# A change to a kernel

A Trainium2 kernel in Tile for eight cores. Each change is traced through the code before it is run; then its result is given, and at the end why.

## The inputs

From the reference program:

~~~python
kernel_name = 'mk_seq_preln_d1_jaxref_r4_edf942'
_drawn_inputs = setup_float32
def setup_float32(seed: int=0):
    np.random.seed(seed)
    _w = jnp.asarray
    def _L0_attn_setup():
        import jax, jax.numpy as jnp
        import numpy as np
        import math
        B, S, D = (8, 512, 256)
        def _trunc_normal(key, shape, fan_in, fan_out):
            std = math.sqrt(2.0 / (fan_in + fan_out))
            return jax.random.truncated_normal(key, -3.0, 3.0, shape, jnp.float32) * std
        key = jax.random.key(0)
        kx, kq, kk, kv, ko = jax.random.split(key, 5)
        return {'in_features': jax.random.normal(kx, (B, S, D), jnp.float32), 'Wq': _trunc_normal(kq, (D, D), D, D), 'Wk': _trunc_normal(kk, (D, D), D, D), 'Wv': _trunc_normal(kv, (D, D), D, D), 'Wo': _trunc_normal(ko, (D, D), D, D)}
    _L0_attn_in = _L0_attn_setup()
    def _L0_ffn_setup():
        import jax, jax.numpy as jnp
        import numpy as np
        E = 8
        D = 256
        H = 512
        TOP_K = 2
        key = jax.random.key(0)
        k_x, k_g, k_w1, k_w2 = jax.random.split(key, 4)
        B, S = (4, 512)
        inp = {'input': jax.random.normal(k_x, (B, S, D), dtype=jnp.float32), 'Wg': jax.random.normal(k_g, (D, E), dtype=jnp.float32) * 0.02, 'W1': jax.random.normal(k_w1, (E, D, H), dtype=jnp.float32) * 0.02, 'b1': jnp.zeros((E, H), dtype=jnp.float32), 'W2': jax.random.normal(k_w2, (E, H, D), dtype=jnp.float32) * 0.02, 'b2': jnp.zeros((E, D), dtype=jnp.float32)}
        return inp
    _L0_ffn_in = _L0_ffn_setup()
    _d = {'L0_attn_in_features': _L0_attn_in['in_features'], 'L0_attn_Wq': _L0_attn_in['Wq'], 'L0_attn_Wk': _L0_attn_in['Wk'], 'L0_attn_Wv': _L0_attn_in['Wv'], 'L0_attn_Wo': _L0_attn_in['Wo'], 'L0_ffn_Wg': _L0_ffn_in['Wg'], 'L0_ffn_W1': _L0_ffn_in['W1'], 'L0_ffn_b1': _L0_ffn_in['b1'], 'L0_ffn_W2': _L0_ffn_in['W2'], 'L0_ffn_b2': _L0_ffn_in['b2']}
    _x0 = _d['L0_attn_in_features']
    _d['L0_attn_in_features'] = jax.random.normal(jax.random.fold_in(jax.random.key(0), 1), (1, 4096, 256), dtype=_x0.dtype)
    del _x0
    return _d
def setup_float32(seed=0):
    import zlib
    import numpy as np
    out = dict(_drawn_inputs(seed))
    spreads = {'L0_ffn_b1': (0.0, 0.365), 'L0_ffn_b2': (0.0, 0.1)}
    factors = {}
    for name, (base, spread) in spreads.items():
        noise = np.random.default_rng([zlib.crc32(name.encode()), seed]).standard_normal(out[name].shape)
        drawn = base * np.exp(spread * noise) if base else spread * noise
        out[name] = jnp.asarray(drawn.astype(out[name].dtype))
    for name, factor in factors.items():
        out[name] = (out[name] * factor).astype(out[name].dtype)
    return out
def setup_inputs():
    return {k: jnp.asarray(v).astype(jnp.bfloat16) for k, v in setup_float32(0).items()}
~~~

## The kernel

This version passes the check below. Parts that the changes do not touch are left out, as marked.

~~~python
import contextlib
import ml_dtypes
import numpy as np
import concourse.bass as bass
import concourse.tile as tile
from concourse import bass_isa, mybir
from concourse.replica_groups import get_cc_xor_peer_info
BF = mybir.dt.bfloat16
F32 = mybir.dt.float32
I32 = mybir.dt.int32
U32 = mybir.dt.uint32
ACT = mybir.ActivationFunctionType
ALU = mybir.AluOpType
AX = mybir.AxisListType
EPS = 1e-5
SCALE = 1.0 / 16.0
CAP = 56
BOUND = 70.0
def input_shard_spec():
    return {}
def kernel(tc, ins, outs):
    nc = tc.nc
    x = ins["L0_attn_in_features"][0]
    out = outs[0][0]
    pid = nc.sync.partition_id()
# ... lines 26 to 38 left out
    st = contextlib.ExitStack()
    with st:
        const = st.enter_context(tc.sbuf_pool(name="const", bufs=1))
# ... lines 42 to 44 left out
        ps_o = st.enter_context(tc.psum_pool(name="ps_o", bufs=1))
        ps_t = st.enter_context(tc.psum_pool(name="ps_t", bufs=3))
        xq = const.tile([128, 4, 256], BF, name="xq")
# ... lines 48 to 50 left out
        EN = mybir.EngineType
# ... lines 52 to 55 left out
        epst = const.tile([128, 1], F32, name="epst")
        nc.vector.memset(epst[:], EPS)
        nc.scalar.preload_act_table_set("natural_log_exp_and_others")
        cb = const.tile([128, 128 + 128 + CAP + 8], BF, name="cb")
        nc.scalar.dma_start(out=cb[:], in_=cb_tab[:, :])
        wts = {n: const.tile([128, 2, 256], BF, name=n) for n in ("Wq", "Wk", "Wv", "Wo")}
        def load_w(eng, n):
            eng.dma_start(out=wts[n][:], in_=ins["L0_attn_" + n].rearrange("(t p) d -> p t d", p=128))
        load_w(nc.scalar, "Wq")
        load_w(nc.scalar, "Wk")
        mask = const.tile([128, 16], BF, name="mask")
        nc.sync.dma_start(out=mask[:], in_=mask_tab[bass.ds(pid, 1), :, :].rearrange("o p i -> (o p) i"))
        ident = cb[:, 0:128]
        upper = cb[:, 128:256]
        iota_c = cb[:, 256:256 + CAP]
        iota8 = cb[:, 256 + CAP:264 + CAP]
        wg = const.tile([128, 2, 8], BF, name="wg")
        nc.sync.dma_start(out=wg[:], in_=ins["L0_ffn_Wg"].rearrange("(t p) e -> p t e", p=128))
        b1r = const.tile([32, 128], BF, name="b1r")
        nc.sync.dma_start(out=b1r[:], in_=ins["L0_ffn_b1"].rearrange("e (t p) -> (e t) p", p=128))
        load_w(nc.sync, "Wv")
        load_w(nc.sync, "Wo")
        w1 = const.tile([128, 8, 2, 512], BF, name="w1")
        w2 = const.tile([128, 8, 4, 256], BF, name="w2")
        w1v = ins["L0_ffn_W1"].rearrange("e (t p) h -> p e t h", p=128)
        w2v = ins["L0_ffn_W2"].rearrange("e (t p) d -> p e t d", p=128)
        xnq = [const.tile([128, 256], BF, name="xnq%d" % j) for j in range(4)]
        xnqT = [const.tile([128, 16, 2, 8], BF, name="xnqT%d" % j) for j in range(4)]
        vn = [const.tile([128, 8, 256], BF, name="vn%d" % j) for j in range(4)]
        xnT = [const.tile([128, 8, 256], BF, name="xnT%d" % j) for j in range(4)]
        qT = [const.tile([128, 2, 256], BF, name="qT%d" % h) for h in range(2)]
        res = [const.tile([128, 256], BF, name="res%d" % j) for j in range(4)]
        late = [const.tile([128, 8, 256], BF, name="late%d" % j) for j in range(4)]
        flags = const.tile([1, 8, 8], F32, name="flags")
        every = [const.tile([128, 8, 256], BF, name="every%d" % j) for j in range(4)]
        cc = st.enter_context(tc.collective(replica_groups=[list(range(8))], shared_outs=[v[:] for v in vn + xnT + every + late + [flags]], sems=17))
        def rsqrt(y, v, n):
            ve = work.tile([128, n], F32, name="nv%d" % n)
            nc.scalar.activation(ve[:], v, ACT.Ln, bias=epst[:])
            nc.scalar.activation(y, ve[:], ACT.Exp, scale=-0.5)
        def ln(dst, src, js):
            n = len(js)
            stats = work.tile([128, n, 6], F32, name="stats%d" % n)
            mv = work.tile([128, n, 2], F32, name="mv%d" % n)
            rstd = work.tile([128, n], F32, name="rstd%d" % n)
            for i, j in enumerate(js):
                nc.vector.bn_stats(out=stats[:, i, :], in_=src(j))
                nc.vector.bn_aggr(out=mv[:, i, :], in_=stats[:, i, :])
            rsqrt(rstd[:], mv[:, :, 1], n)
            for i, j in enumerate(js):
                nc.vector.tensor_scalar(out=dst(j), in0=src(j), scalar1=mv[:, i, 0:1], scalar2=rstd[:, i:i + 1], op0=ALU.subtract, op1=ALU.mult)
        warm = const.tile([128, 512], BF, name="warm")
        nc.vector.memset(warm[:], 0.0)
        pw = ps_s.tile([128, 512], F32, name="pw", tag="s")
        def warm_up(n):
            for _ in range(n):
                nc.tensor.matmul(pw[:], lhsT=warm[:, 0:128], rhs=warm[:], start=True, stop=True)
        warm_up(6)
        stats = const.tile([128, 4, 6], F32, name="statsq")
        mv = const.tile([128, 4, 2], F32, name="mvq")
        std = const.tile([128, 4], F32, name="stdq")
        rstd = const.tile([128, 4], F32, name="rstdq")
        M = const.tile([128, 2, 256], BF, name="M")
        def stat(j):
            nc.vector.bn_stats(out=stats[:, j, :], in_=xq[:, j, :])
        def aggr(j):
            nc.vector.bn_aggr(out=mv[:, j, :], in_=stats[:, j, :])
        def root(js):
            nc.scalar.activation(std[:, js], mv[:, js, 1], ACT.Ln, bias=epst[:])
            nc.scalar.activation(rstd[:, js], std[:, js], ACT.Exp, scale=-0.5)
        def norm(j):
            nc.vector.tensor_scalar(out=xnq[j][:], in0=xq[:, j, :], scalar1=mv[:, j, 0:1], scalar2=rstd[:, j:j + 1], op0=ALU.subtract, op1=ALU.mult)
        def turn(j):
            pt = ps_t.tile([128, 2, 128], BF, name="ptq", tag="t")
            for a in range(2):
                nc.tensor.transpose(pt[:, a, :], xnq[j][:, 128 * a:128 * a + 128], ident)
            nc.vector.tensor_copy(xnqT[j][:].rearrange("p b k a -> p k a b"), pt[:].rearrange("p k (a b) -> p k a b", b=16))
            nc.vector.memset(xnq[j][:, 255:256], 1.0)
        def send_keys(j):
            inc = cc.remote_dma_broadcast_einops(xnT[j][:], xnqT[j][:].rearrange("p b k a -> p (b k a)"), remote_sem=cc.sems[j], repeat="R p f -> S p R f")
            cc.wait_inc(cc.sems[j], inc, acquire=[xnT[j][:]])
            inc = cc.remote_dma_broadcast_einops(
                vn[j][:], xnq[j][:], remote_sem=cc.sems[4 + j], repeat="R (a b) d -> S (R b) a d", sizes=dict(a=8, b=16)
            )
            cc.wait_inc(cc.sems[4 + j], inc, acquire=[vn[j][:]])
        def query(j):
            pt = ps_t.tile([128, 2, 128], F32, name="ptq2", tag="t")
            for a in range(2):
                for k in range(2):
                    nc.tensor.matmul(pt[:, a, :], lhsT=M[:, k, 128 * a:128 * a + 128], rhs=xnqT[j][:, :, k, :].rearrange("p b a -> p a b"), start=(k == 0), stop=(k == 1))
            nc.scalar.copy(qT[j // 2][:, :, 128 * (j % 2):128 * (j % 2) + 128], pt[:])
        pm_ = ps_t.tile([128, 2, 256], F32, name="pm_", tag="t")
        for a in range(2):
            for k in range(2):
                nc.tensor.matmul(pm_[:, a, :], lhsT=wts["Wq"][:, k, 128 * a:128 * a + 128], rhs=wts["Wk"][:, k, :], start=(k == 0), stop=(k == 1))
        warm_up(3)
        stat(0)
        aggr(0)
        root(slice(0, 1))
        stat(1)
        aggr(1)
        root(slice(1, 2))
        nc.scalar.copy(M[:], pm_[:])
        for j in (0, 1):
            norm(j)
        for j in (0, 1):
            turn(j)
            send_keys(j)
        query(0)
        query(1)
        stat(2)
        stat(3)
        aggr(2)
        aggr(3)
        root(slice(2, 4))
        warm_up(5)
        norm(2)
        norm(3)
        wvl = const.tile([128, 2, 1], F32, name="wvl")
        wvd = const.tile([128, 2, 256], BF, name="wvd")
        Wov = const.tile([128, 2, 257], BF, name="Wov")
        WoT = const.tile([128, 2, 256], BF, name="WoT")
        b1t = const.tile([128, 32], F32, name="b1t")
        nb1 = const.tile([128, 32], F32, name="nb1")
        def make_wov0():
            ptw = ps_t.tile([128, 2, 256], BF, name="ptw", tag="t")
            for a in range(2):
                for b in range(2):
                    nc.tensor.transpose(ptw[:, a, 128 * b:128 * b + 128], wts["Wo"][:, b, 128 * a:128 * a + 128], ident)
            nc.vector.tensor_copy(WoT[:], ptw[:])
        def make_wov1():
            pt = ps_t.tile([128, 2, 256], F32, name="ptv", tag="t")
            for a in range(2):
                for k in range(2):
                    nc.tensor.matmul(pt[:, a, :], lhsT=wvd[:, k, 128 * a:128 * a + 128], rhs=WoT[:, k, :], start=(k == 0), stop=(k == 1))
            nc.vector.tensor_copy(Wov[:, :, 0:256], pt[:])
            nc.gpsimd.memset(Wov[:, 0, 256:257], 0.0)
            nc.gpsimd.tensor_copy(Wov[:, 1, 256:257], ident[:, 127:128])
            ptb = ps_t.tile([128, 32], BF, name="ptb", tag="t")
            nc.tensor.transpose(ptb[:], b1r[:], ident[:32, :32])
            nc.vector.tensor_copy(b1t[:], ptb[:])
            nc.gpsimd.tensor_scalar(out=nb1[:], in0=b1t[:], scalar1=-1.0, scalar2=None, op0=ALU.mult)
        ones = const.tile([128, 128], BF, name="ones")
        nc.gpsimd.memset(ones[:], 1.0)
        over = const.tile([128, 36], BF, name="over")
        flag = const.tile([1, 8], F32, name="flag")
        flagf = const.tile([1, 8], F32, name="flagf")
        flagi = const.tile([1, 1], I32, name="flagi")
        def check_queries(h):
            qsq = work.tile([128, 2, 256], BF, name="qsq")
            nc.gpsimd.tensor_tensor(out=qsq[:], in0=qT[h][:], in1=qT[h][:], op=ALU.mult)
            yield
            pn = ps_t.tile([128, 2], F32, name="pn", tag="t")
            for t in range(2):
                for k in range(2):
                    nc.tensor.matmul(pn[:, t:t + 1], lhsT=qsq[:, k, 128 * t:128 * t + 128], rhs=ones[:, 0:1], start=(k == 0), stop=(k == 1))
            nc.vector.tensor_scalar(out=over[:, 2 * h:2 * h + 2], in0=pn[:], scalar1=BOUND * BOUND, scalar2=None, op0=ALU.is_gt)
            yield
        def send_flags():
            pf = ps_t.tile([128, 36], F32, name="pf", tag="t")
            nc.tensor.matmul(pf[:], lhsT=ones[:], rhs=over[:], start=True, stop=True)
            nc.vector.reduce_max(flag[:, 0:1], pf[0:1, :], axis=AX.X)
            nc.gpsimd.tensor_copy(flag[:, 1:8], flag[:, 0:1].to_broadcast([1, 7]))
            inc = cc.remote_dma_broadcast_einops(flags[:], flag[:], remote_sem=cc.sems[12], repeat="R p f -> S p R f")
            cc.wait_inc(cc.sems[12], inc, acquire=[flags[:]])
        def read_flags():
            nc.gpsimd.tensor_tensor(out=flagf[:, 0:4], in0=flags[:, 0:4, 0], in1=flags[:, 4:8, 0], op=ALU.add)
            nc.gpsimd.tensor_tensor(out=flagf[:, 4:6], in0=flagf[:, 0:2], in1=flagf[:, 2:4], op=ALU.add)
            nc.gpsimd.tensor_tensor(out=flagf[:, 6:7], in0=flagf[:, 4:5], in1=flagf[:, 5:6], op=ALU.add)
            nc.gpsimd.tensor_scalar(out=flagi[:], in0=flagf[:, 6:7], scalar1=0.0, scalar2=None, op0=ALU.is_gt)
        OT = [const.tile([128, 2, 256], BF, name="OT%d" % h) for h in range(2)]
        o = {}
        marks = {}
        def qk(h, g):
            c0 = max(0, 16 * (g - 16 * h))
            diag = g >= 16 * h
            if g == 0:
                o[h] = [ps_o.tile([128, 256], F32, name="oacc%d" % d, tag="o%d" % d) for d in range(2)]
            s = ps_s.tile([128, 2, 256], F32, name="s")
            for gi in range(2):
                a, b = divmod(g + gi, 8)
                for k in range(2):
                    mm = nc.tensor.matmul(s[:, gi, c0:], lhsT=xnT[a][:].rearrange("p r (b f) -> p (r b) f", f=16)[:, :, 8 * k + b], rhs=qT[h][:, k, c0:], start=(k == 0), stop=(k == 1))
                    marks.setdefault((h, g), mm)
            pT = ptp.tile([128, 2, 256], BF, name="pT")
            nc.scalar.activation(pT[:, :, c0:], s[:, :, c0:], ACT.Exp, scale=SCALE)
            if diag:
                for gi in range(2):
                    cs = c0 + 16 * gi
                    with tc.high_priority() if h == 1 else contextlib.nullcontext():
                        nc.vector.tensor_mul(pT[:, gi, cs:cs + 16], pT[:, gi, cs:cs + 16], mask[:])
            return pT
        def pv(h, g, pT):
            c0 = max(0, 16 * (g - 16 * h))
            diag = g >= 16 * h
            last = 14
            for gi in range(2):
                cs = c0 + (16 * gi if diag else 0)
                for d in range(2):
                    nc.tensor.matmul(o[h][d][:, cs:], lhsT=vn[(g + gi) // 8][:, (g + gi) % 8, 128 * d:128 * d + 128], rhs=pT[:, gi, cs:], start=(g + gi == 0), stop=(g == last and gi == 1))
            if g == last and h == 0:
                finish(0)
        def finish(h):
            nc.vector.tensor_copy(OT[h][:, 0, :], o[h][0][:])
            nc.scalar.copy(OT[h][:, 1, :], o[h][1][:])
        x2 = [const.tile([128, 2, 256], F32, name="x2_%d" % h) for h in range(2)]
        xn2 = [const.tile([128, 2, 256], BF, name="xn2_%d" % h) for h in range(2)]
        G = [const.tile([128, 2, 8, CAP], BF, name="G%d" % h) for h in range(2)]
        ST = [const.tile([128, 2, 4, 128], BF, name="ST%d" % h) for h in range(2)]
        Y = const.tile([128, 4, 2, 256], BF, name="Y")
        htb = [const.tile([128, 4, 2, 64], BF, name="ht%d" % i) for i in range(8)]
        Gsb = [const.tile([128, 4, 2, 64], BF, name="Gs%d" % i) for i in range(4)]
        xg = [const.tile([128, 2, 4, 4, CAP], BF, name="xg%d" % h) for h in range(2)]
        def route_stages(h):
            v = {}
            def project(t):
                v["pj", t] = pt = ps_t.tile([128, 257], F32, name="pj", tag="t")
                for k in range(2):
                    nc.tensor.matmul(pt[:], lhsT=OT[h][:, k, 128 * t:128 * t + 128], rhs=Wov[:, k, :], start=(k == 0), stop=(k == 1))
            def residual():
                rs = work.tile([128, 2], F32, name="rs")
                for t in range(2):
                    nc.vector.reciprocal(rs[:, t:t + 1], v["pj", t][:, 256:257])
                for t in range(2):
                    nc.vector.scalar_tensor_tensor(out=x2[h][:, t, :], in0=v["pj", t][:, 0:256], scalar=rs[:, t:t + 1], in1=xq[:, 2 * h + t, :], op0=ALU.mult, op1=ALU.add)
            def stats2():
                v["stats"] = work.tile([128, 2, 6], F32, name="stats2")
                v["mv"] = work.tile([128, 2, 2], F32, name="mv2")
                for t in range(2):
                    nc.vector.bn_stats(out=v["stats"][:, t, :], in_=x2[h][:, t, :])
                for t in range(2):
                    nc.vector.bn_aggr(out=v["mv"][:, t, :], in_=v["stats"][:, t, :])
                v["rstd"] = work.tile([128, 2], F32, name="rstd2")
                rsqrt(v["rstd"][:], v["mv"][:, :, 1], 2)
            def norm2():
                for t in range(2):
                    nc.vector.tensor_scalar(out=xn2[h][:, t, :], in0=x2[h][:, t, :], scalar1=v["mv"][:, t, 0:1], scalar2=v["rstd"][:, t:t + 1], op0=ALU.subtract, op1=ALU.mult)
            def transposes():
                pt = ps_t.tile([128, 2, 2, 128], BF, name="ptx", tag="t")
                for t in range(2):
                    for k in range(2):
                        nc.tensor.transpose(pt[:, k, t, :], xn2[h][:, t, 128 * k:128 * k + 128], ident)
                v["xT"] = work.tile([128, 2, 2, 128], BF, name="xT")
                nc.vector.tensor_copy(v["xT"][:], pt[:])
            def logits():
                pl = ps_t.tile([128, 2, 8], F32, name="pl", tag="t")
                for t in range(2):
                    for k in range(2):
                        nc.tensor.matmul(pl[:, t, :], lhsT=v["xT"][:, k, t, :], rhs=wg[:, k, :], start=(k == 0), stop=(k == 1))
                lg = pl
                v["lg"] = lg
            def choose():
                lg = v["lg"]
                m8 = work.tile([128, 2, 8], F32, name="m8")
                i8 = work.tile([128, 2, 8], U32, name="i8")
# ... lines 311 to 314 left out
                oh = work.tile([128, 2, 2, 8], F32, name="oh")
# ... lines 316 to 318 left out
                mk = work.tile([128, 2, 8], BF, name="mk")
                nc.vector.tensor_add(mk[:], oh[:, :, 0, :], oh[:, :, 1, :])
                v.update(m8=m8, oh=oh, mk=mk)
            def slots():
                v["pp"] = ps_t.tile([128, 2, 8], F32, name="pp", tag="t")
                nc.tensor.matmul(v["pp"][:], lhsT=upper, rhs=v["mk"][:], start=True, stop=True)
            def place():
                pp = v["pp"]
                pm = work.tile([128, 2, 8], BF, name="pm")
                nc.vector.scalar_tensor_tensor(out=pm[:], in0=pp[:], scalar=1.0, in1=v["mk"][:], op0=ALU.add, op1=ALU.mult)
                nc.gpsimd.tensor_scalar(out=over[:, 4 + 16 * h:20 + 16 * h], in0=pm[:].rearrange("p t e -> p (t e)"), scalar1=float(CAP), scalar2=None, op0=ALU.is_gt)
                for t in range(2):
                    nc.vector.tensor_tensor(out=G[h][:, t], in0=iota_c.unsqueeze(1).to_broadcast([128, 8, CAP]), in1=pm[:, t].unsqueeze(2).to_broadcast([128, 8, CAP]), op=ALU.is_equal)
            def soft():
                m8 = v["m8"]
                dl = work.tile([128, 2], F32, name="dl")
                nc.vector.tensor_sub(dl[:], m8[:, :, 1], m8[:, :, 0])
                z = work.tile([128, 2], F32, name="z")
                nc.scalar.activation(z[:], dl[:], ACT.Exp)
                v["z"] = z
            def norm_soft():
                z = v["z"]
                s1 = work.tile([128, 2], F32, name="s1")
                s2 = work.tile([128, 2], F32, name="s2")
                nc.vector.tensor_scalar(out=s1[:], in0=z[:], scalar1=1.0, scalar2=None, op0=ALU.add)
                nc.vector.reciprocal(s1[:], s1[:])
                nc.vector.tensor_mul(s2[:], s1[:], z[:])
                v.update(s1=s1, s2=s2)
            def scores():
                oh = v["oh"]
                scb = work.tile([128, 2, 8], BF, name="scb")
                sa = work.tile([128, 2, 8], F32, name="sa")
                sb = work.tile([128, 2, 8], F32, name="sb")
# ... lines 352 to 364 left out
            def gather(t):
                for k in range(2):
                    early = h and not t
                    v["pg", t, k] = pg = (ps_t if early else ps_s).tile([128, 4, 2, CAP], F32, name="pgt" if early else "pg", tag="t" if early else "s")
                    nc.tensor.matmul(pg[:], lhsT=xn2[h][:, t, 128 * k:128 * k + 128], rhs=G[h][:, t], start=True, stop=True)
            def take(t):
                for k in range(2):
                    dst = xg[h][:, k, :, 0:4:3, :] if t == 0 else xg[h][:, k, :, 1:3, :]
                    (nc.vector.tensor_copy if k == 0 and (t or not h) else nc.scalar.copy)(dst, v["pg", t, k][:])
            def scatter(t):
                ptS = ps_t.tile([128, 4, 128], BF, name="ptS", tag="t")
                for k in range(4):
                    nc.tensor.transpose(ptS[:, k, :], v["Gs"][t][:, k].rearrange("p u c -> p (u c)"), ident)
                v["ptS", t] = ptS
            def store(t):
                nc.scalar.copy(ST[h][:, t], v["ptS", t][:])
# ... lines 381 to 392 left out
        def up(i):
            h, e = divmod(i, 8)
            k, u = divmod(e, 2)
            ht = htb[e]
            ph = ps_s.tile([128, 4, 2, CAP], F32, name="ph", tag="s")
            for m in range(4):
                for d in range(2):
                    nc.tensor.matmul(ph[:, m], lhsT=w1[:, e, d, 128 * m:128 * m + 128], rhs=xg[h][:, d, k, 2 * u:2 * u + 2, :], start=(d == 0), stop=(d == 1))
            hts[i] = ht, ph
        def relu(i):
            e = i % 8
            ht, ph = hts[i]
            nc.vector.tensor_tensor(out=ht[:, :, :, 0:CAP], in0=ph[:], in1=nb1[:, 4 * e:4 * e + 4].unsqueeze(2).unsqueeze(3).to_broadcast([128, 4, 2, CAP]), op=ALU.max)
        def b1_slots():
            for e in range(8):
                nc.gpsimd.tensor_copy(htb[e][:, :, :, CAP:CAP + 1], b1t[:, 4 * e:4 * e + 4].unsqueeze(2).unsqueeze(3).to_broadcast([128, 4, 2, 1]))
        def down(i):
            h, e = divmod(i, 8)
            k, u = divmod(e, 2)
            py = ps_t.tile([128, 256], F32, name="py", tag="t")
            for m in range(4):
                nc.tensor.matmul(py[:], lhsT=hts[i][0][:, m].rearrange("p t c -> p (t c)"), rhs=w2[:, e, m, :], start=(m == 0), stop=(m == 3))
            pys[i] = py
        def evict(i):
            k, u = divmod(i % 8, 2)
            py = pys[i]
            nc.scalar.copy(Y[0:CAP + 1, k, u, :], py[0:CAP + 1, :])
            nc.scalar.copy(Y[64:65 + CAP, k, 1 - u, :], py[64:65 + CAP, :])
        def combine(h, k):
            if k == 0:
                po[h] = [ps_o.tile([128, 256], F32, name="po%d" % t, tag="o%d" % t) for t in range(2)]
            for t in range(2):
                nc.tensor.matmul(po[h][t][:], lhsT=ST[h][:, t, k, :], rhs=Y[:, k, t, :], start=(k == 0), stop=(k == 3))
            if k == 3:
                for t in range(2):
                    nc.vector.tensor_add(res[2 * h + t][:], po[h][t][:], x2[h][:, t, :])
                if h == 0:
                    for j in range(2):
                        inc = cc.remote_dma_broadcast_einops(every[j][:], res[j][:], remote_sem=cc.sems[8 + j], repeat="R p d -> S p R d")
                        cc.wait_inc(cc.sems[8 + j], inc, acquire=[every[j][:]])
                        nc.sync.dma_start(out=ov[j], in_=every[j][:])
        def gather_rank0():
            for arm in tc.SwitchCoreId([EN.Pool, EN.SP], n=128):
                r = arm.logical % 8
                to = get_cc_xor_peer_info(arm.logical, r, node_id_4=arm.node_id_4)
                for j in (2, 3):
                    cc.remote_dma(every[j][:, r, :], res[j][:], remote_sem=cc.sems[8 + j], pid=to.peer_pid, routing_id=to.peer_routing_id, dma_engine_mask=to.peer_dma_mask)
                if r == 0:
                    for j in (2, 3):
                        inc = sum(bin(get_cc_xor_peer_info(arm.logical + q, q, node_id_4=arm.node_id_4).peer_dma_mask).count("1") for q in range(8))
                        cc.wait_inc(cc.sems[8 + j], inc, acquire=[every[j][:]])
                        nc.sync.dma_start(out=ov[j], in_=every[j][:])
        ov = out.rearrange("(j p c) d -> j p c d", p=128, c=8)
        pairs = [(0, g) for g in range(0, 16, 2)] + [(1, g) for g in (0, 2, 4, 16, 6, 18, 8, 20, 10, 22, 24, 12, 26, 28, 30, 14)]
        rA = route_stages(0)[1]
        rB = route_stages(1)[1]
        ops = dict(gather_rank0=gather_rank0, finish=finish, up=up, relu=relu, down=down, evict=evict, combine=combine, send_flags=send_flags, read_flags=read_flags)
        ops.update(("A" + n, f) for n, f in rA.items())
        ops.update(("B" + n, f) for n, f in rB.items())
        def steps_of(text):
            for one in text.replace("\n", ",").split(","):
                if one.strip():
                    n, *a = one.split()
                    yield n, *map(int, a)
        def run(text):
            for n, *a in steps_of(text):
                ops[n](*a)
        def load_experts():
            for e in range(8):
                for dd in (nc.sync.dma_start(out=w1[:, e], in_=w1v[:, e]), nc.sync.dma_start(out=w2[:, e], in_=w2v[:, e])):
                    tc.add_manual_dep(dd.ins, marks[(1, 6)].ins.name, mybir.DependencyInfo(mybir.DependencyClass.Sync, mybir.DependencyReason.DATA), reason="weights after the exchange")
        chk = [check_queries(h) for h in range(2)]
        hooks = {
            1: [lambda: query(2), lambda: query(3)], 3: [make_wov0], 5: [make_wov1], 6: [lambda: next(chk[0])], 7: [lambda: next(chk[1]), b1_slots], 11: [lambda: next(chk[0]), lambda: next(chk[1])],
            8: [lambda: run("Aproject 0, Aproject 1, Aresidual, Astats, Anorm")],
            12: [lambda: run("Atransposes")], 13: [lambda: run("Alogits, Achoose")],
            15: [lambda: run("Asoft, Aslots, Anorm_soft, Aplace, Ascores")], 16: [load_experts],
            17: [lambda: run("Agather 0, Atake 0")], 18: [lambda: run("Agather 1, Atake 1")], 22: [lambda: up(0)],
        }
        LOOK = 3
        pts = {i: qk(*pairs[i]) for i in range(LOOK)}
        for j in (2, 3):
            turn(j)
            send_keys(j)
        nc.vector.tensor_copy(wvl[:], wts["Wv"][:, :, 255:256])
        for k in range(2):
            nc.vector.tensor_scalar(out=wvd[:, k, :], in0=wts["Wv"][:, k, :], scalar1=wvl[:, k, :], scalar2=None, op0=ALU.subtract)
        for i in range(len(pairs)):
            if i + LOOK < len(pairs):
                pts[i + LOOK] = qk(*pairs[i + LOOK])
            pv(*pairs[i], pts.pop(i))
            for f in hooks.get(i, []):
                f()
# ... lines 486 to 488 left out
        tail.__enter__()
        run("""
            relu 0, finish 1, up 1, relu 1, Bproject 0, Bproject 1, Bresidual, down 0, evict 0, Ascatter 0, Astore 0
            up 2, Bstats, relu 2, down 1, evict 1, Ascatter 1, Astore 1, Bnorm
            up 3, relu 3, down 2, evict 2, Btransposes
            up 4, relu 4, combine 0 0, down 3, evict 3, Blogits, Bchoose, Bsoft
            up 5, relu 5, down 4, evict 4, Bslots, Bplace, combine 0 1
            up 6, relu 6, Bnorm_soft, Bscores, down 5, evict 5, Bgather 0, Btake 0
            up 7, Bgather 1, Btake 1, relu 7, down 6, evict 6
            up 8, relu 8, down 7, evict 7, combine 0 2
            up 9, relu 9, down 8, evict 8, combine 0 3
            up 10, relu 10, Bscatter 0, Bstore 0, down 9, evict 9, Bscatter 1, Bstore 1, send_flags
            up 11, relu 11, down 10, evict 10, combine 1 0
            up 12, relu 12, down 11, evict 11
            up 13, relu 13, down 12, evict 12, combine 1 1, read_flags
            up 14, relu 14, down 13, evict 13
            up 15, relu 15, down 14, evict 14, combine 1 2, down 15, evict 15, combine 1 3, gather_rank0
        """)
        tail.__exit__(None, None, None)
        order.__exit__(None, None, None)
        def safe_half(h, sl, sl1):
            mneg = sl1.tile([128, 16], F32, name="mneg")
            nc.vector.tensor_scalar(out=mneg[:], in0=mask[:], scalar1=1.0, scalar2=1e30, op0=ALU.subtract, op1=ALU.mult)
            mx = sl1.tile([128, 256], F32, name="mx")
            mall = sl1.tile([128, 256], F32, name="mall")
            oo = [ps_o.tile([128, 256], F32, name="so%d" % d, tag="o%d" % d) for d in range(2)]
            def masked(g):
                c0 = max(0, 16 * (g - 16 * h))
                a, b = divmod(g, 8)
                s = ps_s.tile([128, 256], F32, name="sx", tag="s")
                for k in range(2):
                    nc.tensor.matmul(s[:, c0:], lhsT=xnT[a][:].rearrange("p r (b f) -> p (r b) f", f=16)[:, :, 8 * k + b], rhs=qT[h][:, k, c0:], start=(k == 0), stop=(k == 1))
                sd = sl.tile([128, 256], F32, name="sd")
                nc.vector.tensor_copy(sd[:, c0:], s[:, c0:])
                if g >= 16 * h:
                    nc.vector.tensor_add(sd[:, c0:c0 + 16], sd[:, c0:c0 + 16], mneg[:])
                return c0, sd
            last = 16 * h + 15
            for g in range(last + 1):
                c0, sd = masked(g)
                if g == 0:
                    nc.vector.tensor_copy(mx[:], sd[:])
                else:
                    nc.vector.tensor_max(mx[:, c0:], mx[:, c0:], sd[:, c0:])
            nc.gpsimd.partition_all_reduce(mall[:], mx[:], 128, bass_isa.ReduceOp.max)
            for g in range(last + 1):
                c0, sd = masked(g)
                nc.vector.tensor_sub(sd[:, c0:], sd[:, c0:], mall[:, c0:])
                pT = sl.tile([128, 256], BF, name="pTx")
                nc.scalar.activation(pT[:, c0:], sd[:, c0:], ACT.Exp, scale=SCALE)
                for d in range(2):
                    nc.tensor.matmul(oo[d][:, c0:], lhsT=vn[g // 8][:, g % 8, 128 * d:128 * d + 128], rhs=pT[:, c0:], start=(g == 0), stop=(g == last))
            for d in range(2):
                nc.vector.tensor_copy(OT[h][:, d, :], oo[d][:])
            v, r = route_stages(h)
            for n, *a in steps_of("project 0,project 1,residual,stats,norm,transposes,logits,choose,slots,place,soft,norm_soft,scores"):
                r[n](*a)
            pts = ps_t.tile([8, 2, 128], BF, name="ptsx", tag="t")
            for t in range(2):
                nc.tensor.transpose(pts[:, t, :], v["scb"][:, t, :], ident)
            b2 = sl1.tile([8, 256], BF, name="b2")
            nc.sync.dma_start(out=b2[:], in_=ins["L0_ffn_b2"][:, :])
            scT = sl1.tile([8, 2, 128], BF, name="scT")
            nc.vector.tensor_copy(scT[:], pts[:])
            scf = sl1.tile([128, 2, 8], F32, name="scf")
            nc.vector.tensor_copy(scf[:], v["scb"][:])
            for t in range(2):
                pb = ps_t.tile([128, 256], F32, name="pb", tag="t")
                nc.tensor.matmul(pb[:], lhsT=scT[:, t, :], rhs=b2[:], start=True, stop=True)
                nc.vector.tensor_add(x2[h][:, t, :], x2[h][:, t, :], pb[:])
            for e in range(8):
                ht = sl.tile([128, 4, 256], BF, name="htx")
                for m in range(4):
                    ph = ps_s.tile([128, 256], F32, name="phx", tag="s")
                    for d in range(2):
                        nc.tensor.matmul(ph[:], lhsT=w1[:, e, d, 128 * m:128 * m + 128], rhs=v["xT"][:, d].rearrange("p t q -> p (t q)"), start=(d == 0), stop=(d == 1))
                    nc.scalar.activation(ht[:, m, :], ph[:], ACT.Relu, bias=b1t[:, 4 * e + m:4 * e + m + 1])
                for t in range(2):
                    py = ps_t.tile([128, 256], F32, name="pyx", tag="t")
                    for m in range(4):
                        nc.tensor.matmul(py[:], lhsT=ht[:, m, 128 * t:128 * t + 128], rhs=w2[:, e, m, :], start=(m == 0), stop=(m == 3))
                    nc.vector.scalar_tensor_tensor(out=x2[h][:, t, :], in0=py[:], scalar=scf[:, t, e:e + 1], in1=x2[h][:, t, :], op0=ALU.mult, op1=ALU.add)
            for t in range(2):
                j = 2 * h + t
                rx = sl1.tile([128, 256], BF, name="rx%d" % t)
                nc.vector.tensor_copy(rx[:], x2[h][:, t, :])
                inc = cc.remote_dma_broadcast_einops(late[j][:], rx[:], remote_sem=cc.sems[13 + j], repeat="R p d -> S p R d")
                cc.wait_inc(cc.sems[13 + j], inc, acquire=[late[j][:]])
                nc.sync.dma_start(out=ov[j], in_=late[j][:])
        unsafe = nc.values_load(flagi[:], min_val=0, max_val=1)
        with tc.If(unsafe == 1):
            with tc.sbuf_pool(name="sl", bufs=3) as sl, tc.sbuf_pool(name="sl1", bufs=1) as sl1:
                for h in range(2):
                    safe_half(h, sl, sl1)
~~~

## The check

Each version is built for the chip and then run in the instruction-level simulator with its race detector on. The run must end, and the outputs must be finite and agree with the reference within bounds. A version can fail by a data race, a semaphore race, a deadlock, NaN or inf, wrong values, a read of memory that it has not written, or a refusal by the build. The simulator fills memory that was never written with NaN and refuses most reads of bytes that still belong to an earlier tile. Tile gives a tile its slot at its first write; tiles of one tag take their slots in the order in which the code first writes them, while other ready work may be reordered; a deadlock over slots is found when the kernel is built.

## Change 1, to the kernel above

~~~diff
--- before.py
+++ after.py
@@ -80,15 +80,25 @@
         w1v = ins["L0_ffn_W1"].rearrange("e (t p) h -> p e t h", p=128)
         w2v = ins["L0_ffn_W2"].rearrange("e (t p) d -> p e t d", p=128)
         xnq = [const.tile([128, 256], BF, name="xnq%d" % j) for j in range(4)]
-        xnqT = [const.tile([128, 16, 2, 8], BF, name="xnqT%d" % j) for j in range(4)]
-        vn = [const.tile([128, 8, 256], BF, name="vn%d" % j) for j in range(4)]
-        xnT = [const.tile([128, 8, 256], BF, name="xnT%d" % j) for j in range(4)]
+        parts = [(0, 0, 4), (0, 4, 4), (1, 0, 8), (2, 0, 8), (3, 0, 8)]
+        xnqT = [const.tile([128, 16, 2, w], BF, name="xnqT%d_%d" % (j, a)) for j, a, w in parts]
+        vn = [const.tile([128, w, 256], BF, name="vn%d_%d" % (j, a)) for j, a, w in parts]
+        xnT = [const.tile([128, 8, 32 * w], BF, name="xnT%d_%d" % (j, a)) for j, a, w in parts]
+        def key_tile(g):
+            n = g // 4 if g < 8 else 1 + g // 8
+            return n, g - 8 * parts[n][0] - parts[n][1], parts[n][2]
+        def key_T(g, k):
+            n, a, w = key_tile(g)
+            return xnT[n][:].rearrange("p r (b f) -> p (r b) f", f=2 * w)[:, :, w * k + a]
+        def key_rows(g, d):
+            n, a, w = key_tile(g)
+            return vn[n][:, a, 128 * d:128 * d + 128]
         qT = [const.tile([128, 2, 256], BF, name="qT%d" % h) for h in range(2)]
         res = [const.tile([128, 256], BF, name="res%d" % j) for j in range(4)]
         late = [const.tile([128, 8, 256], BF, name="late%d" % j) for j in range(4)]
         flags = const.tile([1, 8, 8], F32, name="flags")
         every = [const.tile([128, 8, 256], BF, name="every%d" % j) for j in range(4)]
-        cc = st.enter_context(tc.collective(replica_groups=[list(range(8))], shared_outs=[v[:] for v in vn + xnT + every + late + [flags]], sems=17))
+        cc = st.enter_context(tc.collective(replica_groups=[list(range(8))], shared_outs=[v[:] for v in vn + xnT + every + late + [flags]], sems=18))
         def rsqrt(y, v, n):
             ve = work.tile([128, n], F32, name="nv%d" % n)
             nc.scalar.activation(ve[:], v, ACT.Ln, bias=epst[:])
@@ -129,20 +139,24 @@
             pt = ps_t.tile([128, 2, 128], BF, name="ptq", tag="t")
             for a in range(2):
                 nc.tensor.transpose(pt[:, a, :], xnq[j][:, 128 * a:128 * a + 128], ident)
-            nc.vector.tensor_copy(xnqT[j][:].rearrange("p b k a -> p k a b"), pt[:].rearrange("p k (a b) -> p k a b", b=16))
-            nc.vector.memset(xnq[j][:, 255:256], 1.0)
-        def send_keys(j):
-            inc = cc.remote_dma_broadcast_einops(xnT[j][:], xnqT[j][:].rearrange("p b k a -> p (b k a)"), remote_sem=cc.sems[j], repeat="R p f -> S p R f")
-            cc.wait_inc(cc.sems[j], inc, acquire=[xnT[j][:]])
-            inc = cc.remote_dma_broadcast_einops(
-                vn[j][:], xnq[j][:], remote_sem=cc.sems[4 + j], repeat="R (a b) d -> S (R b) a d", sizes=dict(a=8, b=16)
-            )
-            cc.wait_inc(cc.sems[4 + j], inc, acquire=[vn[j][:]])
+            for n, (jn, a, w) in enumerate(parts):
+                if jn == j:
+                    nc.vector.tensor_copy(xnqT[n][:].rearrange("p b k a -> p k a b"), pt[:, :, 16 * a:16 * (a + w)].rearrange("p k (a b) -> p k a b", b=16))
+                    if a == 0:
+                        nc.vector.memset(xnq[j][:, 255:256], 1.0)
+                    inc = cc.remote_dma_broadcast_einops(xnT[n][:], xnqT[n][:].rearrange("p b k a -> p (b k a)"), remote_sem=cc.sems[n], repeat="R p f -> S p R f")
+                    cc.wait_inc(cc.sems[n], inc, acquire=[xnT[n][:]])
+                    inc = cc.remote_dma_broadcast_einops(
+                        vn[n][:], xnq[j][16 * a:16 * (a + w), :], remote_sem=cc.sems[5 + n], repeat="R (a b) d -> S (R b) a d", sizes=dict(a=w, b=16)
+                    )
+                    cc.wait_inc(cc.sems[5 + n], inc, acquire=[vn[n][:]])
         def query(j):
             pt = ps_t.tile([128, 2, 128], F32, name="ptq2", tag="t")
-            for a in range(2):
-                for k in range(2):
-                    nc.tensor.matmul(pt[:, a, :], lhsT=M[:, k, 128 * a:128 * a + 128], rhs=xnqT[j][:, :, k, :].rearrange("p b a -> p a b"), start=(k == 0), stop=(k == 1))
+            for n, (jn, a0, w) in enumerate(parts):
+                if jn == j:
+                    for a in range(2):
+                        for k in range(2):
+                            nc.tensor.matmul(pt[:, a, 16 * a0:16 * (a0 + w)], lhsT=M[:, k, 128 * a:128 * a + 128], rhs=xnqT[n][:, :, k, :].rearrange("p b a -> p a b"), start=(k == 0), stop=(k == 1))
             nc.scalar.copy(qT[j // 2][:, :, 128 * (j % 2):128 * (j % 2) + 128], pt[:])
         pm_ = ps_t.tile([128, 2, 256], F32, name="pm_", tag="t")
         for a in range(2):
@@ -160,7 +174,6 @@
             norm(j)
         for j in (0, 1):
             turn(j)
-            send_keys(j)
         query(0)
         query(1)
         stat(2)
@@ -216,8 +229,8 @@
             nc.tensor.matmul(pf[:], lhsT=ones[:], rhs=over[:], start=True, stop=True)
             nc.vector.reduce_max(flag[:, 0:1], pf[0:1, :], axis=AX.X)
             nc.gpsimd.tensor_copy(flag[:, 1:8], flag[:, 0:1].to_broadcast([1, 7]))
-            inc = cc.remote_dma_broadcast_einops(flags[:], flag[:], remote_sem=cc.sems[12], repeat="R p f -> S p R f")
-            cc.wait_inc(cc.sems[12], inc, acquire=[flags[:]])
+            inc = cc.remote_dma_broadcast_einops(flags[:], flag[:], remote_sem=cc.sems[16], repeat="R p f -> S p R f")
+            cc.wait_inc(cc.sems[16], inc, acquire=[flags[:]])
         def read_flags():
             nc.gpsimd.tensor_tensor(out=flagf[:, 0:4], in0=flags[:, 0:4, 0], in1=flags[:, 4:8, 0], op=ALU.add)
             nc.gpsimd.tensor_tensor(out=flagf[:, 4:6], in0=flagf[:, 0:2], in1=flagf[:, 2:4], op=ALU.add)
@@ -230,12 +243,11 @@
             c0 = max(0, 16 * (g - 16 * h))
             diag = g >= 16 * h
             if g == 0:
-                o[h] = [ps_o.tile([128, 256], F32, name="oacc%d" % d, tag="o%d" % d) for d in range(2)]
+                o[h] = ps_o.tile([128, 2, 256], F32, name="oacc%d" % h, tag="o%d" % h)
             s = ps_s.tile([128, 2, 256], F32, name="s")
             for gi in range(2):
-                a, b = divmod(g + gi, 8)
-                for k in range(2):
-                    mm = nc.tensor.matmul(s[:, gi, c0:], lhsT=xnT[a][:].rearrange("p r (b f) -> p (r b) f", f=16)[:, :, 8 * k + b], rhs=qT[h][:, k, c0:], start=(k == 0), stop=(k == 1))
+                for k in range(2):
+                    mm = nc.tensor.matmul(s[:, gi, c0:], lhsT=key_T(g + gi, k), rhs=qT[h][:, k, c0:], start=(k == 0), stop=(k == 1))
                     marks.setdefault((h, g), mm)
             pT = ptp.tile([128, 2, 256], BF, name="pT")
             nc.scalar.activation(pT[:, :, c0:], s[:, :, c0:], ACT.Exp, scale=SCALE)
@@ -252,12 +264,12 @@
             for gi in range(2):
                 cs = c0 + (16 * gi if diag else 0)
                 for d in range(2):
-                    nc.tensor.matmul(o[h][d][:, cs:], lhsT=vn[(g + gi) // 8][:, (g + gi) % 8, 128 * d:128 * d + 128], rhs=pT[:, gi, cs:], start=(g + gi == 0), stop=(g == last and gi == 1))
+                    nc.tensor.matmul(o[h][:, d, cs:], lhsT=key_rows(g + gi, d), rhs=pT[:, gi, cs:], start=(g + gi + d == 0), stop=(g == last and gi == 1))
             if g == last and h == 0:
                 finish(0)
         def finish(h):
-            nc.vector.tensor_copy(OT[h][:, 0, :], o[h][0][:])
-            nc.scalar.copy(OT[h][:, 1, :], o[h][1][:])
+            nc.scalar.copy(OT[h][:, :, 0:128], o[h][:, :, 0:128])
+            nc.vector.tensor_copy(OT[h][:, :, 128:256], o[h][:, :, 128:256])
         x2 = [const.tile([128, 2, 256], F32, name="x2_%d" % h) for h in range(2)]
         xn2 = [const.tile([128, 2, 256], BF, name="xn2_%d" % h) for h in range(2)]
         G = [const.tile([128, 2, 8, CAP], BF, name="G%d" % h) for h in range(2)]
@@ -428,22 +440,23 @@
                     nc.vector.tensor_add(res[2 * h + t][:], po[h][t][:], x2[h][:, t, :])
                 if h == 0:
                     for j in range(2):
-                        inc = cc.remote_dma_broadcast_einops(every[j][:], res[j][:], remote_sem=cc.sems[8 + j], repeat="R p d -> S p R d")
-                        cc.wait_inc(cc.sems[8 + j], inc, acquire=[every[j][:]])
+                        inc = cc.remote_dma_broadcast_einops(every[j][:], res[j][:], remote_sem=cc.sems[10 + j], repeat="R p d -> S p R d")
+                        cc.wait_inc(cc.sems[10 + j], inc, acquire=[every[j][:]])
                         nc.sync.dma_start(out=ov[j], in_=every[j][:])
+        pieces = [(j, slice(64 * u, 64 * u + 64)) for j in (2, 3) for u in range(2)]
         def gather_rank0():
             for arm in tc.SwitchCoreId([EN.Pool, EN.SP], n=128):
                 r = arm.logical % 8
                 to = get_cc_xor_peer_info(arm.logical, r, node_id_4=arm.node_id_4)
-                for j in (2, 3):
-                    cc.remote_dma(every[j][:, r, :], res[j][:], remote_sem=cc.sems[8 + j], pid=to.peer_pid, routing_id=to.peer_routing_id, dma_engine_mask=to.peer_dma_mask)
+                for n, (j, q) in enumerate(pieces):
+                    cc.remote_dma(every[j][q, r, :], res[j][q, :], remote_sem=cc.sems[12 + n], pid=to.peer_pid, routing_id=to.peer_routing_id, dma_engine_mask=to.peer_dma_mask)
                 if r == 0:
-                    for j in (2, 3):
+                    for n, (j, q) in enumerate(pieces):
                         inc = sum(bin(get_cc_xor_peer_info(arm.logical + q, q, node_id_4=arm.node_id_4).peer_dma_mask).count("1") for q in range(8))
-                        cc.wait_inc(cc.sems[8 + j], inc, acquire=[every[j][:]])
-                        nc.sync.dma_start(out=ov[j], in_=every[j][:])
+                        cc.wait_inc(cc.sems[12 + n], inc, acquire=[every[j][q]])
+                        nc.sync.dma_start(out=ov[j][q], in_=every[j][q])
         ov = out.rearrange("(j p c) d -> j p c d", p=128, c=8)
-        pairs = [(0, g) for g in range(0, 16, 2)] + [(1, g) for g in (0, 2, 4, 16, 6, 18, 8, 20, 10, 22, 24, 12, 26, 28, 30, 14)]
+        pairs = [(0, 0), (0, 2), (0, 4), (0, 6), (1, 0), (1, 2), (0, 8), (0, 10), (0, 12), (0, 14)] + [(1, g) for g in (4, 16, 6, 18, 8, 20, 10, 22, 24, 12, 26, 28, 30, 14)]
         rA = route_stages(0)[1]
         rB = route_stages(1)[1]
         ops = dict(gather_rank0=gather_rank0, finish=finish, up=up, relu=relu, down=down, evict=evict, combine=combine, send_flags=send_flags, read_flags=read_flags)
@@ -464,16 +477,15 @@
         chk = [check_queries(h) for h in range(2)]
         hooks = {
             1: [lambda: query(2), lambda: query(3)], 3: [make_wov0], 5: [make_wov1], 6: [lambda: next(chk[0])], 7: [lambda: next(chk[1]), b1_slots], 11: [lambda: next(chk[0]), lambda: next(chk[1])],
-            8: [lambda: run("Aproject 0, Aproject 1, Aresidual, Astats, Anorm")],
-            12: [lambda: run("Atransposes")], 13: [lambda: run("Alogits, Achoose")],
-            15: [lambda: run("Asoft, Aslots, Anorm_soft, Aplace, Ascores")], 16: [load_experts],
-            17: [lambda: run("Agather 0, Atake 0")], 18: [lambda: run("Agather 1, Atake 1")], 22: [lambda: up(0)],
+            10: [lambda: run("Aproject 0, Aproject 1, Aresidual, Astats, Anorm")],
+            13: [lambda: run("Atransposes")], 14: [lambda: run("Alogits, Achoose")],
+            16: [lambda: run("Asoft, Aslots, Anorm_soft, Aplace, Ascores")], 15: [load_experts],
+            18: [lambda: run("Agather 0, Atake 0")], 19: [lambda: run("Agather 1, Atake 1")], 22: [lambda: up(0)],
         }
         LOOK = 3
         pts = {i: qk(*pairs[i]) for i in range(LOOK)}
         for j in (2, 3):
             turn(j)
-            send_keys(j)
         nc.vector.tensor_copy(wvl[:], wts["Wv"][:, :, 255:256])
         for k in range(2):
             nc.vector.tensor_scalar(out=wvd[:, k, :], in0=wts["Wv"][:, k, :], scalar1=wvl[:, k, :], scalar2=None, op0=ALU.subtract)
@@ -506,6 +518,7 @@
         """)
         tail.__exit__(None, None, None)
         order.__exit__(None, None, None)
+        rx = {}
         def safe_half(h, sl, sl1):
             mneg = sl1.tile([128, 16], F32, name="mneg")
             nc.vector.tensor_scalar(out=mneg[:], in0=mask[:], scalar1=1.0, scalar2=1e30, op0=ALU.subtract, op1=ALU.mult)
@@ -514,10 +527,9 @@
             oo = [ps_o.tile([128, 256], F32, name="so%d" % d, tag="o%d" % d) for d in range(2)]
             def masked(g):
                 c0 = max(0, 16 * (g - 16 * h))
-                a, b = divmod(g, 8)
                 s = ps_s.tile([128, 256], F32, name="sx", tag="s")
                 for k in range(2):
-                    nc.tensor.matmul(s[:, c0:], lhsT=xnT[a][:].rearrange("p r (b f) -> p (r b) f", f=16)[:, :, 8 * k + b], rhs=qT[h][:, k, c0:], start=(k == 0), stop=(k == 1))
+                    nc.tensor.matmul(s[:, c0:], lhsT=key_T(g, k), rhs=qT[h][:, k, c0:], start=(k == 0), stop=(k == 1))
                 sd = sl.tile([128, 256], F32, name="sd")
                 nc.vector.tensor_copy(sd[:, c0:], s[:, c0:])
                 if g >= 16 * h:
@@ -537,7 +549,7 @@
                 pT = sl.tile([128, 256], BF, name="pTx")
                 nc.scalar.activation(pT[:, c0:], sd[:, c0:], ACT.Exp, scale=SCALE)
                 for d in range(2):
-                    nc.tensor.matmul(oo[d][:, c0:], lhsT=vn[g // 8][:, g % 8, 128 * d:128 * d + 128], rhs=pT[:, c0:], start=(g == 0), stop=(g == last))
+                    nc.tensor.matmul(oo[d][:, c0:], lhsT=key_rows(g, d), rhs=pT[:, c0:], start=(g == 0), stop=(g == last))
             for d in range(2):
                 nc.vector.tensor_copy(OT[h][:, d, :], oo[d][:])
             v, r = route_stages(h)
@@ -569,14 +581,14 @@
                         nc.tensor.matmul(py[:], lhsT=ht[:, m, 128 * t:128 * t + 128], rhs=w2[:, e, m, :], start=(m == 0), stop=(m == 3))
                     nc.vector.scalar_tensor_tensor(out=x2[h][:, t, :], in0=py[:], scalar=scf[:, t, e:e + 1], in1=x2[h][:, t, :], op0=ALU.mult, op1=ALU.add)
             for t in range(2):
-                j = 2 * h + t
-                rx = sl1.tile([128, 256], BF, name="rx%d" % t)
-                nc.vector.tensor_copy(rx[:], x2[h][:, t, :])
-                inc = cc.remote_dma_broadcast_einops(late[j][:], rx[:], remote_sem=cc.sems[13 + j], repeat="R p d -> S p R d")
-                cc.wait_inc(cc.sems[13 + j], inc, acquire=[late[j][:]])
-                nc.sync.dma_start(out=ov[j], in_=late[j][:])
+                rx[2 * h + t] = sl1.tile([128, 256], BF, name="rx%d" % (2 * h + t))
+                nc.vector.tensor_copy(rx[2 * h + t][:], x2[h][:, t, :])
         unsafe = nc.values_load(flagi[:], min_val=0, max_val=1)
         with tc.If(unsafe == 1):
             with tc.sbuf_pool(name="sl", bufs=3) as sl, tc.sbuf_pool(name="sl1", bufs=1) as sl1:
                 for h in range(2):
                     safe_half(h, sl, sl1)
+                inc = sum(cc.remote_dma_broadcast_einops(late[j][:], rx[j][:], remote_sem=cc.sems[17], repeat="R p d -> S p R d") for j in range(4))
+                cc.wait_inc(cc.sems[17], inc, acquire=[l[:] for l in late])
+                for j in range(4):
+                    nc.sync.dma_start(out=ov[j], in_=late[j][:])
~~~

### Trace

1. Hunks in diff order.
- `parts` has five entries. It shapes `xnqT`, `vn` and `xnT`, and `key_tile`, `key_T` and `key_rows` index them. `sems` goes from 17 to 18.
- `turn` absorbs `send_keys`, using sems 0 to 4 and 5 to 9. `query` loops over parts into one `ptq2` bank (tag `t`).
- The early `send_keys(j)` call goes. Flags move to sem 12 → 16.
- `qk`, `pv` and `finish`: `o[h]` is now one `[128, 2, 256]` F32 tile under tag `o0` or `o1`. Start is `g + gi + d == 0`, and `finish` splits by columns.
- `combine` uses sems 10 and 11. `gather_rank0` sends half-partition pieces on sems 12 to 15.
- `pairs` is reordered and hooks 8 to 18 shift. The late `send_keys` call goes.
- `safe_half`: new key accessors, `rx` kept in a dict, one exchange on sem 17 after both halves.

2. Key indices. For g=0, n=0, a=0, w=4. For g=5, n=1 and a=5-0-4=1. For g=8, n=1+1=2, `parts[2]=(1, 0, 8)`, a=0. For g=31, n=4, a=31-24=7. `xnT` has 32w columns, which is 16·2·w. `f=2 * w` with index `w * k + a` picks block a of plane k, matching the sent order `(b k a)`. For w=8 this is the old `8 * k + b`. The indices hold.

3. `turn(0)`. The part copies read `pt[:, :, 0:64]` and `pt[:, :, 64:128]`, each split into 4 by 16, which equals `[.., w, 16]`. The memset of column 255 runs at `a == 0`, after both transposes have read `xnq[0]` and before either value send, so both halves carry the ones column. The source `xnq[0][64:128]` is 64 rows = 4·16, matching `sizes=dict(a=w, b=16)`. Every byte sent has been written.

4. Semaphores. Could two streams share one? Keys use 0..4, values 5..9, `every` 0 and 1 use 10 and 11, pieces use 12..15, flags 16, late 17. Sem 17 takes four broadcasts, and the single wait is for the sum of all four, so no smaller threshold on it can be met by the wrong one. Eighteen semaphores are declared, indices 0..17, so all are in range.

5. `query`. The tile is 2·128·4 = 1024 bytes, one bank. For j=0 the groups run n=0 a=0, n=0 a=1, n=1 a=0, n=1 a=1, each with k=0 starting and k=1 adding. The Trainium skill's PSUM page says a starting matmul clears the bank's bits but not its data. Each group is finished before the next starts, so finished sums survive.

6. Accumulators. `o[h]` is 2·256·4 = 2048 bytes, exactly one bank. At g=0, gi=0, d=0, start is true and clears the bits of the whole bank, as the PSUM page states. At d=1, start is false, the bits of columns 256..511 are clear, and the product overwrites. cs is 0 there for both halves: h=0 because c0=0 and gi=0, h=1 because g=0 is not diagonal. gi=1 then adds. This is the page's idiom of one start per bank with disjoint columns. Matmuls land in issue order by the same page. The two readers in `finish` touch one bank from two engines within one tile, which Tile serializes.

7. Pool `ps_o`. Both halves now accumulate at once, `o[0]` under `o0` and `o[1]` under `o1`. Later `po0`/`po1` reuse these tags after `finish(0)` and `finish(1)` have been written in the code. Two tags of one bank each, as before.

8. The reordered `pairs`. Indices: 0 (0,0), 1 (0,2), 2 (0,4), 3 (0,6), 4 (1,0), 5 (1,2), 6 (0,8), up to 9 (0,14), then 10 (1,4), 11 (1,16), 12 (1,6). The count is 10+14 = 24, as before.
Question: is `qT[1]` written before the first half-1 score reads it?
The writers are `query(2)` and `query(3)`, through `nc.scalar.copy(qT[j // 2][:, :, ...], pt[:])`. `query(0)` and `query(1)` write only `qT[0]`. The only calls for 2 and 3 are in hook `1: [lambda: query(2), lambda: query(3)]`.

9. The loop by hand, LOOK=3. Before it, `qk` runs for pairs 0, 1, 2, all h=0.
- i=0: `qk(*pairs[3])` = (0,6), then `pv` of pair 0; no hook 0.
- i=1: `pts[i + LOOK] = qk(*pairs[i + LOOK])` is `qk(1, 0)`. It comes first in the body. Its matmul has `rhs=qT[h][:, k, c0:]` with h=1, c0=0: all of `qT[1]`. Then `pv` of pair 1 runs, and only then the loop `for f in hooks.get(i, [])` calls `query(2)` and `query(3)`.

So four matmuls read all 256 columns of both planes of `qT[1]` before any instruction in the code writes it. Before the change, (1,0) stood at index 8 and was issued at i=5, four trips after the hook.

10. Could anything save it? Tile derives dependencies from program order, so the read has no producer and the later copy becomes a write after a read: it is held behind the read, not moved ahead of it. The omitted lines 26 to 55 precede the allocation of `qT`, the later omitted route lines lie in functions called after i=1, and 486 to 488 come after the hook calls that end the printed loop body. None can write `qT[1]` in time. `qT[1]` is a const tile whose first write comes after the read, so the bytes are unwritten.

11. Remaining places. Pair 5 is issued at i=2, after the hook, and is sound. `finish(0)` runs at i=9 in `pv(0, 14)`, before hook 10 uses `OT[0]`. `marks[(1, 6)]` is set at i=9 (pair 12), before `load_experts` at 15. `check_queries` at hooks 6 and 7 reads `qT` late enough.

12. `gather_rank0`. The inner `q` belongs to the generator, so the slice `q` survives. `ov[j][q]` and `every[j][q]` are both 64 by 8 by 256. The four waits cover the four stores.

13. `safe_half`. `rx` has four distinct names in the open `sl1` pool, written in both halves before the sends. Parts of `choose`, `scores` and `route_stages` are left out and nothing rests on them.

14. Weighing. The fault found is certain on every schedule: `qk(1, 0)` at i=1 reads `qT[1]` ahead of hook 1. The forecast is a read of memory that was never written. Were it let through, the simulator's NaN fill would reach the scores, and a builder that stopped on a tile read before its slot would be a less likely first symptom.

Verdict before the run: it reads memory that it has not written, or goes out of bounds (chance of passing: 3 in 100).

### Result

The version read memory that it had not written, or went out of bounds.

~~~text
concourse.bass_interp.WorkerFailure: Worker process crashed during simulation: 1 (exit code 1), 2 (exit code 1), 3 (exit code 1), 6 (exit code 1), 8 (exit code 1)
Worker 1 raised RuntimeError: Attempt to read data for sbuf tensor qT1_162 (id: 38) accessed memory that's uninitialized
(The other workers' errors are in this exception's `raised`, and on stderr.)
~~~

## Why change 1 failed

Another version passed the same check. Against the failing version:

~~~diff
--- before.py
+++ after.py
@@ -264,7 +264,7 @@
             for gi in range(2):
                 cs = c0 + (16 * gi if diag else 0)
                 for d in range(2):
-                    nc.tensor.matmul(o[h][:, d, cs:], lhsT=key_rows(g + gi, d), rhs=pT[:, gi, cs:], start=(g + gi + d == 0), stop=(g == last and gi == 1))
+                    nc.tensor.matmul(o[h][:, d, cs:], lhsT=key_rows(g + gi, d), rhs=pT[:, gi, cs:], start=(g + gi + d == 0), stop=(g == last and gi + d == 2))
             if g == last and h == 0:
                 finish(0)
         def finish(h):
@@ -476,7 +476,7 @@
                     tc.add_manual_dep(dd.ins, marks[(1, 6)].ins.name, mybir.DependencyInfo(mybir.DependencyClass.Sync, mybir.DependencyReason.DATA), reason="weights after the exchange")
         chk = [check_queries(h) for h in range(2)]
         hooks = {
-            1: [lambda: query(2), lambda: query(3)], 3: [make_wov0], 5: [make_wov1], 6: [lambda: next(chk[0])], 7: [lambda: next(chk[1]), b1_slots], 11: [lambda: next(chk[0]), lambda: next(chk[1])],
+            0: [lambda: query(2), lambda: query(3)], 3: [make_wov0], 5: [make_wov1], 6: [lambda: next(chk[0])], 7: [lambda: next(chk[1]), b1_slots], 11: [lambda: next(chk[0]), lambda: next(chk[1])],
             10: [lambda: run("Aproject 0, Aproject 1, Aresidual, Astats, Anorm")],
             13: [lambda: run("Atransposes")], 14: [lambda: run("Alogits, Achoose")],
             16: [lambda: run("Asoft, Aslots, Anorm_soft, Aplace, Ascores")], 15: [load_experts],
~~~

`qT[1]` is read before anything in the code writes it. Its only writers are `query(2)` and `query(3)`, called by the hook at `1:`, through `nc.scalar.copy(qT[j // 2][...], pt[:])`.

The new `pairs` puts (1, 0) at index 4. With `LOOK = 3`, trip i=1 first executes `pts[i + LOOK] = qk(*pairs[i + LOOK])`, that is `qk(1, 0)`, and its four matmuls take `rhs=qT[h][:, k, c0:]` with c0 = 0. Only afterwards does the same trip reach `for f in hooks.get(i, [])`. Tile derives dependencies from code order, so the later copies become writes after that read and cannot precede it. The message names `qT1_162` as uninitialized. In the kernel before change 1, (1, 0) stood at index 8 and was issued at i=5, after the hook.

Moving the hook to `0:` places both queries after `turn(2)` and `turn(3)` and before trip 1, which cures the order. The deciding rule is Tile's code-order dependencies together with the printed code; the message supplies the tensor.

On a chip (not run) the scores of pair (1, 0) would use leftover SBUF bytes, so half 1 would be wrong. `check_queries` reads `qT` only after it is filled and would not flag this.

The trace in hindsight. Steps 8 and 9 decided it: the only writers of `qT[1]` sit in hook 1, and `qk(1, 0)` is issued earlier in the same trip. Recounted: index 4, issued at i=1; formerly index 8, issued at i=5; two gi times two k makes four matmuls. Step 10 is wrong on one point: of the left-out lines after `store`, 381 to 392 must hold the return of `route_stages`, which runs at `rA = route_stages(0)[1]`, before the loop, so not all of the left-out route lines lie in functions called after i=1; the message, not that sentence, settles that `qT[1]` was unwritten. The result confirms the tensor and that the build let the read through, closing step 14's doubt about an earlier refusal. No second fault was named. Step 6 tested the start flag alone; the stop flag went untested, and this result does not settle it. Step 10 rested partly on left-out lines, though only on where they stand. Step 13 said that nothing rested on its left-out parts.

To carry over. When iterations of a software-pipelined loop are reordered, recompute at which trip the look-ahead issues each one, and check that the hook writing its operands runs in an earlier trip, since hooks here run at the end of the body.
